# A change to a kernel

A Trainium2 kernel in Tile for eight cores. Each change is traced through the code before it is run; then its result is given, and at the end why.

## The inputs

From the reference program:

~~~python
kernel_name = 'mk_conv_seq_d2_conv_nchw512_0b164e'
~~~

The reference program's inputs, by name, type and shape, before any split over the cores:

~~~text
x: bfloat16 [8, 512, 32, 32]
L0_conv_gn_gamma: bfloat16 [512]
L0_conv_gn_beta: bfloat16 [512]
L0_conv_wq: bfloat16 [512, 512]
L0_conv_bq: bfloat16 [512]
L0_conv_wk: bfloat16 [512, 512]
L0_conv_bk: bfloat16 [512]
L0_conv_wv: bfloat16 [512, 512]
L0_conv_bv: bfloat16 [512]
L0_conv_wo: bfloat16 [512, 512]
L0_conv_bo: bfloat16 [512]
L0_conv_ln_gamma: bfloat16 [512]
L0_conv_ln_beta: bfloat16 [512]
L1_conv_gn_scale: bfloat16 [512]
L1_conv_gn_bias: bfloat16 [512]
L1_conv_qkv_w: bfloat16 [1536, 512]
L1_conv_qkv_b: bfloat16 [1536]
L1_conv_proj_w: bfloat16 [512, 512]
L1_conv_proj_b: bfloat16 [512]
~~~

## The kernel

This version passes the check below.

~~~python
import math
from collections import deque
import concourse.bass as bass
from concourse import mybir
from concourse.kernels.custom_comms.operand import get_peer_info
from concourse.libnrt import PhysicalAddress, logical_to_physical_core_id
from concourse.masks import make_identity
BF = mybir.dt.bfloat16
F32 = mybir.dt.float32
ALU = mybir.AluOpType
AF = mybir.ActivationFunctionType
ENG = mybir.EngineType
P = 128
C = 512
T = 1024
NT = C // P
RMIN, RMAX = math.exp(-64.0), math.exp(40.0)
GROUPS = [list(range(8))]
def _rsqrt(nc, small, dst, src):
    lnv = small.tile([P, dst.shape[1]], F32, name="lnv", bufs=4)
    nc.scalar.activation(out=lnv[:], in_=src, func=AF.Ln)
    nc.scalar.activation(out=dst, in_=lnv[:], func=AF.Exp, scale=-0.5)
def _mean_e2(nc, small, me, stats, ct, nchunk):
    mv = small.tile([P, 2], F32, name="mv", bufs=4)
    nc.vector.bn_aggr(out=mv[:], in_=stats[:, ct, 0:nchunk, :])
    nc.vector.tensor_copy(out=me[:, 0, ct:ct + 1], in_=mv[:, 0:1])
    nc.vector.scalar_tensor_tensor(out=me[:, 1, ct:ct + 1], in0=mv[:, 0:1], scalar=mv[:, 0:1], in1=mv[:, 1:2],
                                   op0=ALU.mult, op1=ALU.add)
def _gn_coef(nc, small, pg, gamma, beta):
    mu = small.tile([P, NT], F32, name="mu")
    nc.vector.tensor_copy(out=mu[:], in_=pg[:, 0, :])
    m2 = small.tile([P, NT], F32, name="m2")
    nc.vector.tensor_tensor(out=m2[:], in0=pg[:, 0, :], in1=mu[:], op=ALU.mult)
    ve = small.tile([P, NT], F32, name="ve")
    nc.vector.scalar_tensor_tensor(out=ve[:], in0=pg[:, 1, :], scalar=1e-5, in1=m2[:], op0=ALU.add, op1=ALU.subtract)
    rs = small.tile([P, NT], F32, name="rs")
    _rsqrt(nc, small, rs[:], ve[:])
    a = small.tile([P, NT], F32, name="ga")
    nc.vector.tensor_tensor(out=a[:], in0=rs[:], in1=gamma, op=ALU.mult)
    t = small.tile([P, NT], F32, name="gt")
    nc.vector.tensor_tensor(out=t[:], in0=mu[:], in1=a[:], op=ALU.mult)
    b = small.tile([P, NT], F32, name="gb")
    nc.vector.tensor_tensor(out=b[:], in0=beta, in1=t[:], op=ALU.subtract)
    return a, b
def input_shard_spec():
    return {}
def kernel(tc, ins, outs):
    nc = tc.nc
    out = outs[0]
    with tc.sbuf_pool(name="const", bufs=1) as const:
        with (
            tc.sbuf_pool(name="work", bufs=1) as work,
            tc.sbuf_pool(name="pp", bufs=9) as pp,
            tc.sbuf_pool(name="small", bufs=3) as small,
            tc.psum_pool(name="spool", bufs=3) as spool,
            tc.psum_pool(name="apool", bufs=1) as apool,
            tc.psum_pool(name="mpool", bufs=1) as mpool,
            tc.manual_schedule(engines={ENG.PE, ENG.Activation, ENG.Pool, ENG.DVE}),
        ):
            unsafe, shared = _emit(tc, nc, ins, out, const, work, pp, small, spool, apool, mpool)
        flag = nc.values_load(unsafe[0:1, 0:1], min_val=0, max_val=1)
        with tc.If(flag > 0):
            _careful(tc, nc, ins, out, *shared)
def _careful(tc, nc, ins, out, wT, cvec, cvec4, ident, gmat, e0, bo_row):
    xin = ins["x"].rearrange("b (ct p) h w -> b p ct (h w)", p=P)
    ov = out.rearrange("b (m p) h w -> b p m (h w)", p=P)
    with (
        tc.sbuf_pool(name="cwork", bufs=1) as work,
        tc.sbuf_pool(name="csmall", bufs=2) as small,
        tc.psum_pool(name="cs", bufs=2) as spool,
        tc.psum_pool(name="ct", bufs=1) as tpool,
        tc.psum_pool(name="ca", bufs=1) as apool,
        tc.psum_pool(name="cm", bufs=1) as mpool,
        tc.For_i(0, 8) as bi,
    ):
        xb = work.tile([P, NT, T], BF, name="cxb")
        nc.sync.dma_start(out=xb[:], in_=xin[bass.ds(bi, 1)].rearrange("b p ct t -> (b p) ct t"))
        x1 = work.tile([P, NT, T], BF, name="cx1")
        xn = work.tile([P, NT, T], BF, name="cxn")
        qt = work.tile([P, NT, T], BF, name="cqt")
        kt = work.tile([P, NT, T], BF, name="ckt")
        v = work.tile([P, 8, C], BF, name="cv")
        ctxT = work.tile([P, NT, T], BF, name="cctxT")
        o = work.tile([P, NT, T], BF, name="co")
        def layer(src, w, gamma, beta, biasq, biask, biasv, scale):
            stats = small.tile([P, NT, 2, 6], F32, name="cstats")
            me = small.tile([P, 2, NT], F32, name="cme")
            for ct in range(NT):
                for j in range(2):
                    nc.vector.bn_stats(out=stats[:, ct, j, :], in_=src[:, ct, j * 512:(j + 1) * 512])
                _mean_e2(nc, small, me, stats, ct, 2)
            pg = mpool.tile([P, 2, NT], F32, name="m")
            nc.tensor.matmul(pg[:], gmat[:].rearrange("p a b -> p (a b)"), me[:], start=True, stop=True)
            a, b = _gn_coef(nc, small, pg, gamma, beta)
            for ct in range(NT):
                nc.vector.tensor_scalar(out=xn[:, ct, :], in0=src[:, ct, :], scalar1=a[:, ct:ct + 1], scalar2=b[:, ct:ct + 1],
                                        op0=ALU.mult, op1=ALU.add)
            for dst, name, bias in ((qt, "q", biasq), (kt, "k", biask)):
                for p in range(NT):
                    ps = spool.tile([P, T], F32, name="cS")
                    for h in range(2):
                        for ct in range(NT):
                            nc.tensor.matmul(ps[:, h * 512:(h + 1) * 512], wT[name + w][:, ct, p * P:(p + 1) * P],
                                             xn[:, ct, h * 512:(h + 1) * 512], start=ct == 0, stop=ct == NT - 1)
                    nc.scalar.activation(out=dst[:, p, :], in_=ps[:], func=AF.Identity, bias=bias(p))
            for k in range(8):
                ps = mpool.tile([P, C], F32, name="m")
                for ct in range(NT):
                    nc.tensor.matmul(ps[:], xn[:, ct, k * P:(k + 1) * P], wT["v" + w][:, ct, :], start=ct == 0, stop=ct == NT - 1)
                nc.vector.tensor_copy(out=v[:, k, :], in_=ps[:])
            for t in range(8):
                pc = apool.tile([P, 8, 64], F32, name="cA")
                den = small.tile([P, 8, 1], F32, name="cden")
                for hd in range(8):
                    p, r = hd // 2, slice(hd % 2 * 64, hd % 2 * 64 + 64)
                    ps = spool.tile([P, T], F32, name="cS")
                    for h in range(2):
                        nc.tensor.matmul(ps[:, h * 512:(h + 1) * 512], qt[r, p, t * P:(t + 1) * P], kt[r, p, h * 512:(h + 1) * 512],
                                         start=True, stop=True, tile_position=(hd % 2 * 64, 0))
                    mx = small.tile([P, 1], F32, name="cmx")
                    nc.vector.tensor_reduce(out=mx[:], in_=ps[:], axis=mybir.AxisListType.X, op=ALU.max)
                    nm = small.tile([P, 1], F32, name="cnm")
                    nc.vector.tensor_scalar(out=nm[:], in0=mx[:], scalar1=-scale, scalar2=None, op0=ALU.mult)
                    pr = small.tile([P, T], BF, name="cP")
                    nc.scalar.activation(out=pr[:], in_=ps[:], func=AF.Exp, scale=scale, bias=nm[:], accum_out=den[:, hd, :])
                    pt = tpool.tile([P, 8, P], BF, name="cT")
                    for k in range(8):
                        nc.tensor.transpose(pt[:, k, :], pr[:, k * P:(k + 1) * P], ident[:])
                    prT = small.tile([P, 8, P], BF, name="cPT")
                    nc.vector.tensor_copy(out=prT[:], in_=pt[:])
                    for k in range(8):
                        nc.tensor.matmul(pc[:, hd, :], prT[:, k, :], v[:, k, hd * 64:(hd + 1) * 64],
                                         start=(k == 0 and hd == 0), stop=k == 7, skip_group_check=True)
                rd = small.tile([P, 8, 1], F32, name="crd")
                nc.vector.reciprocal(out=rd[:], in_=den[:])
                ctx = small.tile([P, 8, 64], BF, name="cctx")
                nc.vector.tensor_tensor(out=ctx[:], in0=pc[:], in1=rd[:].broadcast_to([P, 8, 64]), op=ALU.mult)
                pt = mpool.tile([P, NT, P], BF, name="m")
                for p in range(NT):
                    nc.tensor.transpose(pt[:, p, :], ctx[:, 2 * p:2 * p + 2, :].rearrange("p a b -> p (a b)"), ident[:])
                for p in range(NT):
                    nc.vector.tensor_scalar(out=ctxT[:, p, t * P:(t + 1) * P], in0=pt[:, p, :], scalar1=biasv(p), scalar2=None, op0=ALU.add)
        layer(xb, "0", cvec4("L0_conv_gn_gamma"), cvec4("L0_conv_gn_beta"), lambda p: cvec("L0_conv_bq", p),
              lambda p: cvec("L0_conv_bk", p), lambda p: cvec("L0_conv_bv", p), 64.0 ** -0.25)
        for ct in range(NT):
            nc.vector.tensor_scalar(out=xb[:, ct, :], in0=xb[:, ct, :], scalar1=cvec("L0_conv_ln_beta", ct), scalar2=None, op0=ALU.add)
        for t in range(8):
            ps = mpool.tile([P, C], F32, name="m")
            for ct in range(NT):
                nc.tensor.matmul(ps[:], ctxT[:, ct, t * P:(t + 1) * P], wT["o0"][:, ct, :], start=ct == 0, stop=False)
            nc.tensor.matmul(ps[:], e0[:], bo_row[:], start=False, stop=True)
            y = small.tile([P, C], BF, name="cy")
            st = small.tile([P, 6], F32, name="cst")
            nc.vector.bn_stats(out=st[:], in_=ps[:])
            mv = small.tile([P, 2], F32, name="cmv")
            nc.vector.bn_aggr(out=mv[:], in_=st[:])
            ve = small.tile([P, 1], F32, name="cve")
            nc.vector.tensor_scalar(out=ve[:], in0=mv[:, 1:2], scalar1=1e-5, scalar2=None, op0=ALU.add)
            rs = small.tile([P, 1], F32, name="crs")
            _rsqrt(nc, small, rs[:], ve[:])
            nc.vector.tensor_scalar(out=y[:], in0=ps[:], scalar1=mv[:, 0:1], scalar2=rs[:], op0=ALU.subtract, op1=ALU.mult)
            pt = mpool.tile([P, NT, P], BF, name="m")
            for ct in range(NT):
                nc.tensor.transpose(pt[:, ct, :], y[:, ct * P:(ct + 1) * P], ident[:])
            for ct in range(NT):
                nc.vector.scalar_tensor_tensor(out=x1[:, ct, t * P:(t + 1) * P], in0=pt[:, ct, :], scalar=cvec("L0_conv_ln_gamma", ct),
                                               in1=xb[:, ct, t * P:(t + 1) * P], op0=ALU.mult, op1=ALU.add)
        layer(x1, "1", cvec4("L1_conv_gn_scale"), cvec4("L1_conv_gn_bias"), lambda p: cvec("L1_conv_qkv_b", p),
              lambda p: cvec("L1_conv_qkv_b", 4 + p), lambda p: cvec("L1_conv_qkv_b", 8 + p), 0.125)
        for m in range(NT):
            for h in range(2):
                ps = mpool.tile([P, C], F32, name="m")
                for ct in range(NT):
                    nc.tensor.matmul(ps[:], wT["o1"][:, ct, m * P:(m + 1) * P], ctxT[:, ct, h * 512:(h + 1) * 512],
                                     start=ct == 0, stop=ct == NT - 1)
                nc.vector.scalar_tensor_tensor(out=o[:, m, h * 512:(h + 1) * 512], in0=ps[:], scalar=cvec("L1_conv_proj_b", m),
                                               in1=x1[:, m, h * 512:(h + 1) * 512], op0=ALU.add, op1=ALU.add)
        nc.sync.dma_start(out=ov[bass.ds(bi, 1)].rearrange("b p m t -> (b p) m t"), in_=o[:])
class Work:
    def __init__(self):
        self.items = []
        self.done = {}
        self.later = []
        self.g = 0
    def push(self, keys, fn, cost, deps=()):
        self.items.append((keys, fn, cost, [d if isinstance(d, tuple) and isinstance(d[1], int) and isinstance(d[0], tuple) else (d, 1) for d in deps]))
    def run(self, item, queued=True):
        if queued:
            self.items.remove(item)
        for key, _ in item[3]:
            self.need(key)
        item[1]()
        for key in item[0]:
            self.done[key] = self.g
    def need(self, key):
        while key not in self.done:
            item = next((i for i in self.items if key in i[0]), None)
            assert item is not None, key
            self.run(item)
    def fill(self, most):
        for item in self.items:
            if item[2] <= most and all(k in self.done and self.done[k] + d <= self.g for k, d in item[3]):
                self.run(item)
                return item[2]
        return 0.0
    def flush(self):
        due = [fn for g, fn in self.later if g <= self.g]
        self.later = [(g, fn) for g, fn in self.later if g > self.g]
        for fn in due:
            fn()
    def drain_before(self, t0):
        for item in list(self.items):
            if item in self.items and item[0][0][-1] != t0:
                self.run(item)
JOBS = [(p, t0, 256) for t0 in (0, 256, 512) for p in range(4)]
JOBS += [(p, t0, 128) for t0 in (768, 896) for p in range(4)]
LAST = 896
RANGES = [(0, 256), (256, 512), (512, 768), (768, 896), (896, 1024)]
def _job_start(t):
    return t // 2 * 256 if t < 6 else t * P
def _emit(tc, nc, ins, out, const, work, pp, small, spool, apool, mpool):
    xb = work.tile([P, NT, T], BF, name="xb")
    pid = nc.sync.partition_id()
    xin = ins["x"].rearrange("b (ct p) h w -> b ct p (h w)", p=P)
    for ct in range(NT):
        nc.sync.dma_start(out=xb[:, ct, :], in_=xin[bass.ds(pid, 1), ct].rearrange("b p t -> (b p) t"))
    wsrc = [
        ("q0", ins["L0_conv_wq"], 0), ("k0", ins["L0_conv_wk"], 0), ("v0", ins["L0_conv_wv"], 0), ("o0", ins["L0_conv_wo"], 0),
        ("q1", ins["L1_conv_qkv_w"], 0), ("k1", ins["L1_conv_qkv_w"], C), ("v1", ins["L1_conv_qkv_w"], 2 * C),
        ("o1", ins["L1_conv_proj_w"], 0),
    ]
    wT = {}
    for name, src, r0 in wsrc:
        wT[name] = const.tile([P, NT, C], BF, name="wT_" + name)
        for ct in range(NT):
            nc.sync.dma_start_transpose(out=wT[name][:, ct, :], in_=src[r0:r0 + C, ct * P:(ct + 1) * P])
    rows = [
        ("L0_conv_gn_gamma", 4), ("L0_conv_gn_beta", 4), ("L0_conv_bq", 4), ("L0_conv_bk", 4),
        ("L0_conv_bv", 4), ("L0_conv_ln_gamma", 4), ("L0_conv_ln_beta", 4),
        ("L1_conv_gn_scale", 4), ("L1_conv_gn_bias", 4), ("L1_conv_qkv_b", 12), ("L1_conv_proj_b", 4),
    ]
    nrow = sum(n for _, n in rows)
    vrows = [const.tile([16, P], BF, name="vrow0"), const.tile([nrow - 16, P], BF, name="vrow1")]
    col = {}
    r0 = 0
    nc.scalar.preload_act_table_set("natural_log_exp_and_others")
    ident = const.tile([P, P], BF, name="ident")
    make_identity(nc, ident[:])
    gmat = const.tile([P, 8, 16], F32, name="gmat")
    nc.gpsimd.memset(gmat[:], 1.0 / 16.0)
    nc.gpsimd.affine_select(out=gmat[:], in_=gmat[:], compare_op=ALU.is_ge, fill=0.0, base=0,
                            pattern=[[-16, 8], [0, 16]], channel_multiplier=1)
    nc.gpsimd.affine_select(out=gmat[:], in_=gmat[:], compare_op=ALU.is_ge, fill=0.0, base=15,
                            pattern=[[16, 8], [0, 16]], channel_multiplier=-1)
    for i, (name, n) in enumerate(rows):
        eng, part, off = (nc.scalar, vrows[0], 0) if i < 4 else (nc.gpsimd, vrows[1], 16)
        eng.dma_start(out=part[r0 - off:r0 - off + n, :], in_=ins[name].rearrange("(n p) -> n p", p=P))
        col[name] = r0
        r0 += n
    bo_row = const.tile([P, C], BF, name="bo_row")
    nc.vector.memset(bo_row[:], 0.0)
    nc.gpsimd.dma_start(out=bo_row[0:1, :], in_=ins["L0_conv_bo"].rearrange("(a n) -> a n", a=1))
    e0 = const.tile([P, P], BF, name="e0")
    nc.vector.memset(e0[:], 0.0)
    nc.vector.memset(e0[0:1, :], 1.0)
    gsum = const.tile([P, 8, 16], F32, name="gsum")
    nc.vector.tensor_scalar(out=gsum[:], in0=gmat[:], scalar1=1.0 / T, scalar2=None, op0=ALU.mult)
    cols = const.tile([P, nrow], F32, name="cols")
    def cvec(name, i):
        return cols[:, col[name] + i:col[name] + i + 1]
    def cvec4(name, off=0):
        return cols[:, col[name] + off:col[name] + off + 4]
    def ps_big():
        return spool.tile([P, 2, 512], F32, name="S")
    def ps_misc(shape, dt=F32):
        return mpool.tile(shape, dt, name="m")
    def warm(n):
        ps = ps_big()
        for i in range(n):
            nc.tensor.matmul(ps[:, i % 2, :], ident[:], bo_zero[:], start=True, stop=True)
    def load_cols(part):
        c0, n = (0, 16) if part == 0 else (16, nrow - 16)
        psv = ps_misc([P, n], BF)
        nc.tensor.transpose(psv[:], vrows[part][:], ident[0:n, 0:n])
        nc.vector.tensor_copy(out=cols[:, c0:c0 + n], in_=psv[:])
    def apply_gn(src, dst, a, b):
        for h in range(2):
            s, d = slice(h * 512, h * 512 + 512), dst[h]
            for ct in range(NT):
                if ct == 3:
                    nc.scalar.activation(out=d[:, ct, :], in_=src[:, ct, s], func=AF.Identity, scale=a[:, ct:ct + 1], bias=b[:, ct:ct + 1])
                else:
                    nc.vector.tensor_scalar(out=d[:, ct, :], in0=src[:, ct, s], scalar1=a[:, ct:ct + 1], scalar2=b[:, ct:ct + 1],
                                            op0=ALU.mult, op1=ALU.add)
    qk_tiles = {(n, p, h): work.tile([P, 512], BF, name=f"{n}t{p}{h}") for n in "qk" for p in range(NT) for h in range(2)}
    vx = [work.tile([P, 2, 8, 65], BF, name=f"vx{i}") for i in range(4)]
    for i in range(4):
        nc.vector.memset(vx[i][:, :, :, 64:65], 1.0)
    ctxT = {(p, t0): work.tile([P, nt], BF, name=f"ctxT{p}_{t0}") for p, t0, nt in JOBS}
    def ctx_cols(p, t):
        t0 = _job_start(t)
        return ctxT[p, t0][:, t * P - t0:(t + 1) * P - t0]
    rall = work.tile([P, 2, 64], F32, name="rall")
    mhalf = const.tile([P, 1], F32, name="mhalf")
    nc.vector.memset(mhalf[:], -0.5)
    bo_zero = const.tile([P, C], BF, name="bo_zero")
    nc.vector.memset(bo_zero[:], 0.0)
    def run_layer(xn, w, biasq, biask, biasv, scale, on_range, tail, after_qk):
        wk = Work()
        def qk(n, p, h, ps):
            for ct in range(NT):
                nc.tensor.matmul(ps, wT[n + w][:, ct, p * P:(p + 1) * P], xn[h][:, ct, :], start=ct == 0, stop=ct == NT - 1)
        def put(n, p, h, ps, on_act):
            o, bias = qk_tiles[n, p, h][:], biasq if n == "q" else biask
            if on_act:
                nc.scalar.activation(out=o, in_=ps, func=AF.Identity, bias=bias(p))
            else:
                nc.vector.tensor_scalar(out=o, in0=ps, scalar1=bias(p), scalar2=None, op0=ALU.add)
        def qk_item(n, p, h):
            def fn():
                ps = ps_misc([P, 512])
                qk(n, p, h, ps[:])
                put(n, p, h, ps[:], False)
            return fn
        def lead_qk(n, p, h, ps, on_act):
            qk(n, p, h, ps)
            put(n, p, h, ps, on_act)
            wk.done[(n, p, h)] = -9
        def lead_v(k2):
            ps = ps_big()
            for e in range(2):
                k = 2 * k2 + e
                for ct in range(NT):
                    nc.tensor.matmul(ps[:, e, :], xn[k // 4][:, ct, k % 4 * P:(k % 4 + 1) * P], wT["v" + w][:, ct, :], start=ct == 0, stop=ct == NT - 1)
            nc.vector.tensor_copy(out=vx[k2][:, :, :, 0:64], in_=ps[:].rearrange("p e (h d) -> p e h d", d=64))
        def ctx_item(parts):
            def fn():
                nt = parts[0][3]
                ps = (spool.tile([P, 4, 512], BF, name="S")[:, 0:len(parts), 0:nt] if parts[0][2] >= 768
                      else ps_misc([P, len(parts), nt], BF)[:])
                for n, (ctx, p, t0, _) in enumerate(parts):
                    for j in range(nt // P):
                        nc.tensor.transpose(ps[:, n, j * P:(j + 1) * P], ctx[:, 2 * j:2 * j + 2, :].rearrange("p a b -> p (a b)"), ident[:])
                for n, (_, p, t0, _) in enumerate(parts):
                    nc.vector.tensor_scalar(out=ctxT[p, t0][:], in0=ps[:, n, :], scalar1=biasv(p), scalar2=None, op0=ALU.add)
            return fn
        def push_qk(n, p, h):
            wk.push([(n, p, h)], qk_item(n, p, h), 1.0)
        for key in (("q", 1, 0), ("k", 1, 0), ("k", 1, 1), ("k", 2, 0), ("q", 2, 0), ("k", 2, 1), ("q", 3, 0), ("k", 3, 0), ("k", 3, 1)):
            push_qk(*key)
        for p in range(4):
            push_qk("q", p, 1)
        units = [(p, t0, nt, u) for p, t0, nt in JOBS for u in range(nt // 64)]
        n_units = len(units)
        ptile = {}
        acc = {}
        pend = []
        def emit_s(i):
            p, t0, nt, u = units[i]
            ne = 512 // nt
            wk.need(("q", p, t0 // 512))
            wk.need(("k", p, u * ne // 4))
            s = ps_big()
            for e in range(ne):
                for h in range(2):
                    k = ne * u + e
                    nc.tensor.matmul(s[:, h, e * nt:(e + 1) * nt], qk_tiles["k", p, k // 4][h * 64:(h + 1) * 64, k % 4 * P:(k % 4 + 1) * P],
                                     qk_tiles["q", p, t0 // 512][h * 64:(h + 1) * 64, t0 % 512:t0 % 512 + nt], start=True, stop=True,
                                     tile_position=(h * 64, 0), skip_group_check=True)
            pt = pp.tile([P, 2, 512], BF, name="pt")
            nc.scalar.activation(out=pt[:], in_=s[:], func=AF.Exp, scale=scale)
            ptile[i] = pt
        def emit_av(i):
            p, t0, nt, u = units[i]
            ne, nj = 512 // nt, nt // 64
            pt = ptile.pop(i)
            if u == 0:
                acc[0] = apool.tile([P, 4, 65], F32, name="acc")
            a = acc[0]
            for e in range(ne):
                k = ne * u + e
                for j in range(nj):
                    qc, h = j // 2, j % 2
                    c0 = e * nt + qc * P
                    nc.tensor.matmul(a[:, j, :], pt[:, h, c0:c0 + P], vx[k // 2][:, k % 2, 2 * p + h, :],
                                     start=(k == 0 and j == 0), stop=(k == 7), skip_group_check=True)
            if u == nj - 1:
                c0 = sum(m // 64 for _, _, m in JOBS[:JOBS.index((p, t0, nt))])
                r = rall[:, int(w), c0:c0 + nj].rearrange("p (a b) -> p a b", b=1)
                nc.vector.reciprocal(out=r, in_=a[:, 0:nj, 64:65])
                ctx = small.tile([P, 4, 64], BF, name="ctx", bufs=8)
                nc.vector.tensor_tensor(out=ctx[:, 0:nj, :], in0=a[:, 0:nj, 0:64], in1=r.broadcast_to([P, nj, 64]), op=ALU.mult)
                pend.append((ctx, p, t0, nt))
                if sum(x[3] for x in pend) == 512 or (t0 == LAST and p >= 2):
                    wk.done[("x", p, t0)] = wk.g
                    wk.push([("c", x[1], x[2]) for x in pend], ctx_item(pend[:]), 0.1 if t0 >= 768 else 0.25, [("x", p, t0)])
                    pend.clear()
                if p == 3:
                    if t0 < LAST:
                        on_range(wk, t0, t0 + nt)
        lead_qk("q", 0, 0, ps_misc([P, 512])[:], False)
        lead_qk("k", 0, 0, apool.tile([P, 512], F32, name="acc")[:], True)
        lead_qk("k", 0, 1, ps_misc([P, 512])[:], False)
        after_qk()
        emit_s(0)
        lead_v(0)
        for k2 in range(1, 4):
            emit_s(k2)
            wk.fill(1.0)
            lead_v(k2)
        emit_s(4)
        wk.fill(1.0)
        emit_s(5)
        ns, na = 6, 0
        while ns < n_units:
            wk.g += 1
            emit_s(ns)
            emit_s(ns + 1)
            ns += 2
            wk.flush()
            wk.fill(0.1)
            cheap = wk.fill(0.3)
            if ns < 12:
                wk.fill(1.0)
            lag = 6 if ns < 20 else 4 if ns < 36 else 2
            while ns - na > lag:
                emit_av(na)
                na += 1
            if cheap < 0.3:
                wk.fill(1.0)
        wk.g += 1
        wk.need(("c", 0, LAST))
        while na < n_units:
            emit_av(na)
            na += 1
        finish = tail(wk)
        wk.need(("c", 3, LAST))
        finish()
    stats0 = work.tile([P, NT, 2, 6], F32, name="stats0")
    me0 = work.tile([P, 2, NT], F32, name="me0")
    junk = work.tile([P, T], BF, name="junk")
    junk2 = work.tile([P, 256], BF, name="junk2")
    for ct in (2,):
        nc.scalar.activation(out=junk[:], in_=xb[:, ct, :], func=AF.Identity, scale=1.0 / T, accum_out=me0[:, 0, ct:ct + 1])
        nc.scalar.activation(out=junk[:], in_=xb[:, ct, :], func=AF.Square, scale=1.0 / 32.0, accum_out=me0[:, 1, ct:ct + 1])
    for ct in (0, 1, 3):
        for j in range(2):
            nc.vector.bn_stats(out=stats0[:, ct, j, :], in_=xb[:, ct, j * 512:(j + 1) * 512])
        _mean_e2(nc, small, me0, stats0, ct, 2)
    warm(10)
    load_cols(0)
    warm(6)
    xn = [work.tile([P, NT, 512], BF, name=f"xn{h}") for h in range(2)]
    gm = gmat[:].rearrange("p a b -> p (a b)")
    gs = gsum[:].rearrange("p a b -> p (a b)")
    pg = ps_misc([P, 2, NT])
    nc.tensor.matmul(pg[:], gm, me0[:], start=True, stop=True)
    warm(6)
    apply_gn(xb, xn, *_gn_coef(nc, small, pg, cvec4("L0_conv_gn_gamma"), cvec4("L0_conv_gn_beta")))
    xres = xb
    def after_qk0():
        load_cols(1)
        for ct in range(NT):
            nc.gpsimd.tensor_scalar(out=xres[:, ct, :], in0=xb[:, ct, :], scalar1=cvec("L0_conv_ln_beta", ct), scalar2=None, op0=ALU.add)
        n = every[tlast].shape[2]
        nc.gpsimd.memset(every[tlast][:, :, n - 2:n], 1.0)
    x1 = work.tile([P, NT, T], BF, name="x1")
    me1 = [work.tile([P, 2, NT], F32, name=f"me1_{i}") for i in range(len(RANGES))]
    ys = {}
    def proj0_item(wk, t):
        def fn():
            ps = ps_misc([P, 512])
            for ct in range(NT):
                nc.tensor.matmul(ps[:], ctx_cols(ct, t), wT["o0"][:, ct, :], start=ct == 0, stop=False)
            nc.tensor.matmul(ps[:], e0[:], bo_row[:], start=False, stop=True)
            z = small.tile([P, 512], BF, name="lz", bufs=3)
            nc.scalar.copy(out=z[:], in_=ps[:])
            st = small.tile([P, 6], F32, name="lst")
            nc.vector.bn_stats(out=st[:], in_=z[:])
            mv = small.tile([P, 2], F32, name="lmv")
            nc.vector.bn_aggr(out=mv[:], in_=st[:])
            rs = small.tile([P, 1], F32, name="lrs")
            ve = small.tile([P, 1], F32, name="lve")
            nc.vector.tensor_scalar(out=ve[:], in0=mv[:, 1:2], scalar1=1e-5, scalar2=None, op0=ALU.add)
            nc.gpsimd.tensor_tensor(out=rs[:], in0=ve[:], in1=mhalf[:], op=ALU.pow)
            y = small.tile([P, 512], BF, name="ly", bufs=6)
            ys[t] = y
            wk.later.append((wk.g + 2, lambda: nc.vector.tensor_scalar(out=y[:], in0=z[:], scalar1=mv[:, 0:1], scalar2=rs[:],
                                                                       op0=ALU.subtract, op1=ALU.mult)))
        return fn
    def ln0(t0, t1, end=False):
        n = (t1 - t0) // P
        i = RANGES.index((t0, t1))
        ps = ps_misc([P, NT, t1 - t0], BF)
        for ct in range(NT):
            for j in range(n):
                nc.tensor.transpose(ps[:, ct, j * P:(j + 1) * P], ys[t0 // P + j][:, ct * P:(ct + 1) * P], ident[:])
        def scale(c):
            nc.vector.scalar_tensor_tensor(out=x1[:, c, t0:t1], in0=ps[:, c, :], scalar=cvec("L0_conv_ln_gamma", c),
                                           in1=xres[:, c, t0:t1], op0=ALU.mult, op1=ALU.add, accum_out=me1[i][:, 0, c:c + 1])
        def square(c):
            if t0 >= 512:
                nc.scalar.activation(out=junk[:, 0:t1 - t0], in_=x1[:, c, t0:t1], func=AF.Square, accum_out=me1[i][:, 1, c:c + 1])
            else:
                nc.vector.scalar_tensor_tensor(out=junk2[:, 0:t1 - t0], in0=x1[:, c, t0:t1], scalar=1.0, in1=x1[:, c, t0:t1],
                                               op0=ALU.mult, op1=ALU.mult, accum_out=me1[i][:, 1, c:c + 1])
        def total():
            if i == 1:
                nc.vector.tensor_tensor(out=me1[0][:], in0=me1[0][:], in1=me1[1][:], op=ALU.add)
        if end:
            return [f for c in range(NT) for f in (lambda c=c: scale(c), lambda c=c: square(c))]
        return [lambda c=c: scale(c) for c in range(NT)] + [lambda c=c: square(c) for c in range(NT)] + [total]
    def ln0_item(wk, t0, t1):
        def fn():
            steps = ln0(t0, t1)
            for step in steps[:NT]:
                step()
            wk.later.extend((wk.g + (9 if t0 == 512 else 1), step) for step in steps[NT:])
        return fn
    def on_range0(wk, t0, t1):
        for t in range(t0 // P, t1 // P):
            wk.push([("p", t)], proj0_item(wk, t), 1.0, [("c", p, _job_start(t)) for p in range(4)])
        for a in range(t0, t1, 256):
            b = min(a + 256, t1)
            wk.push([("l", a)], ln0_item(wk, a, b), 0.3, [(("p", t), 3) for t in range(a // P, b // P)])
    def tail0(wk):
        wk.flush()
        wk.items = [i for i in wk.items if i[0] != [("l", 768)]]
        for _, square in wk.later:
            square()
        steps = ln0(768, LAST)
        for c in range(2):
            steps[c]()
            steps[NT + c]()
        pb = ps_big()
        ps = pb[:, 0, :]
        t = LAST // P
        nc.tensor.matmul(ps, e0[:], bo_row[:], start=True, stop=False)
        for ct in range(3):
            nc.tensor.matmul(ps, ctx_cols(ct, t), wT["o0"][:, ct, :], start=False, stop=False)
        def finish():
            nc.tensor.matmul(ps, ctx_cols(3, t), wT["o0"][:, 3, :], start=False, stop=True)
            warm(6)
            for c in range(2, NT):
                steps[c]()
                steps[NT + c]()
            st = small.tile([P, 6], F32, name="lst")
            nc.vector.bn_stats(out=st[:], in_=ps)
            mv = small.tile([P, 2], F32, name="lmv")
            nc.vector.bn_aggr(out=mv[:], in_=st[:])
            ve = small.tile([P, 1], F32, name="lve")
            nc.vector.tensor_scalar(out=ve[:], in0=mv[:, 1:2], scalar1=1e-5, scalar2=None, op0=ALU.add)
            rs = small.tile([P, 1], F32, name="lrs")
            _rsqrt(nc, small, rs[:], ve[:])
            for i in (2, 3):
                nc.vector.tensor_tensor(out=me1[0][:], in0=me1[0][:], in1=me1[i][:], op=ALU.add)
            y = small.tile([P, 512], BF, name="ly", bufs=6)
            nc.vector.tensor_scalar(out=y[:], in0=ps, scalar1=mv[:, 0:1], scalar2=rs[:], op0=ALU.subtract, op1=ALU.mult)
            ys[t] = y
            for step in ln0(LAST, T, end=True):
                step()
            warm(2)
        return finish
    ranges = RANGES[:3] + [(768, 1024)]
    tlast = ranges[-1][0]
    def width(t0, t1):
        return NT * (t1 - t0) + (2 if t0 == tlast else 0)
    def tokens(t, t0, t1):
        return t[:, 0:NT * (t1 - t0)].rearrange("p (m t) -> p m t", m=NT)
    every = {t0: work.tile([P, 7, width(t0, t1)], BF, name=f"every{t0}") for t0, t1 in ranges}
    ones = const.tile([P, 1], F32, name="ones")
    nc.vector.memset(ones[:], 1.0)
    unsafe = const.tile([1, 1], mybir.dt.int32, name="unsafe")
    run_layer(xn, "0", lambda p: cvec("L0_conv_bq", p), lambda p: cvec("L0_conv_bk", p), lambda p: cvec("L0_conv_bv", p),
              64.0 ** -0.25, on_range0, tail0, after_qk0)
    xn1 = xn
    pg = ps_misc([P, 2, NT])
    nc.tensor.matmul(pg[:], gs, me1[0][:], start=True, stop=False)
    nc.tensor.matmul(pg[:], gs, me1[-1][:], start=False, stop=True)
    warm(8)
    apply_gn(x1, xn1, *_gn_coef(nc, small, pg, cvec4("L1_conv_gn_scale"), cvec4("L1_conv_gn_bias")))
    ov = out.rearrange("b (m p) h w -> b p m (h w)", p=P)
    def own_flag(o):
        hi = small.tile([P, 1], F32, name="rhi")
        lo = small.tile([P, 1], F32, name="rlo")
        nc.vector.tensor_reduce(out=hi[:], in_=rall[:].rearrange("p a b -> p (a b)"), axis=mybir.AxisListType.X, op=ALU.max)
        nc.vector.tensor_reduce(out=lo[:], in_=rall[:].rearrange("p a b -> p (a b)"), axis=mybir.AxisListType.X, op=ALU.min)
        ok = small.tile([P, 1], F32, name="rok")
        nc.vector.tensor_scalar(out=ok[:], in0=hi[:], scalar1=RMAX, scalar2=None, op0=ALU.is_le)
        n = o.shape[1]
        nc.vector.scalar_tensor_tensor(out=o[:, n - 2:n], in0=lo[:].broadcast_to([P, 2]), scalar=RMIN, in1=ok[:].broadcast_to([P, 2]),
                                       op0=ALU.is_ge, op1=ALU.mult)
    def all_flags(o):
        n = o.shape[1]
        ok7 = small.tile([P, 1], F32, name="ok7")
        nc.vector.tensor_reduce(out=ok7[:], in_=every[tlast][:, :, n - 1], axis=mybir.AxisListType.X, op=ALU.min)
        ok8 = small.tile([P, 1], F32, name="ok8")
        nc.vector.tensor_tensor(out=ok8[:], in0=ok7[:], in1=o[:, n - 1:n], op=ALU.mult)
        ps = ps_misc([1, 1])
        nc.tensor.matmul(ps[:], ok8[:], ones[:], start=True, stop=True)
        nc.vector.tensor_scalar(out=unsafe[:], in0=ps[:], scalar1=127.5, scalar2=None, op0=ALU.is_lt)
    def chip_peer(arm, rank):
        node = arm.node_id_4
        return PhysicalAddress.from_phys(logical_to_physical_core_id(arm.logical - arm.logical % 8 + rank, node), node_id=node)
    with tc.collective(replica_groups=GROUPS, shared_outs=[every[t0][:] for t0, _ in ranges], sems=len(ranges)) as cc:
        def gather(o, t0, t1):
            i = ranges.index((t0, t1))
            for arm in tc.SwitchCoreId([ENG.Pool, ENG.SP], n=256):
                rank = arm.logical % 8
                if rank == 0:
                    if i == 0:
                        cc.wait_entry_barrier(synchronizes=[every[a][:] for a, _ in ranges])
                    inc = sum(get_peer_info(chip_peer(arm, r), arm.pa).peer_dma_mask.bit_count() for r in range(1, 8))
                    cc.wait_inc(cc.sems[i], inc, acquire=[every[t0][:]])
                    nc.sync.dma_start(out=ov[0, :, :, t0:t1], in_=tokens(o, t0, t1))
                    for b in range(1, 8):
                        nc.sync.dma_start(out=ov[b, :, :, t0:t1], in_=tokens(every[t0][:, b - 1, :], t0, t1))
                else:
                    to = get_peer_info(arm.pa, chip_peer(arm, 0))
                    cc.remote_dma(every[t0][:, rank - 1, :], o[:], remote_sem=cc.sems[i], pid=to.peer_pid,
                                  routing_id=to.peer_routing_id, dma_engine_mask=to.peer_dma_mask)
        pieces = {t0: work.tile([P, width(t0, t1)], BF, name=f"o{t0}") for t0, t1 in ranges}
        def piece(t0):
            r0, r1 = next(r for r in ranges if r[0] <= t0 < r[1])
            return pieces[r0], r0, r1, tokens(pieces[r0], r0, r1)
        def proj1_item(ms, t0, t1):
            def fn():
                n = t1 - t0
                o, r0, r1, view = piece(t0)
                ps = ps_misc([P, len(ms), n])
                for i, m in enumerate(ms):
                    for ct in range(NT):
                        nc.tensor.matmul(ps[:, i, :], wT["o1"][:, ct, m * P:(m + 1) * P], ctxT[ct, t0][:], start=ct == 0, stop=ct == NT - 1)
                for i, m in enumerate(ms):
                    nc.vector.scalar_tensor_tensor(out=view[:, m, t0 - r0:t1 - r0], in0=ps[:, i, :], scalar=cvec("L1_conv_proj_b", m),
                                                   in1=x1[:, m, t0:t1], op0=ALU.add, op1=ALU.add)
                if ms[-1] == 3 and t1 == r1:
                    gather(o, r0, r1)
            return fn
        def on_range1(wk, t0, t1):
            step = 512 // (t1 - t0)
            deps = [("c", p, s) for p in range(4) for _, s, _ in JOBS if t0 <= s < t1]
            for m in range(0, NT, step):
                wk.push([("p", m, t0)], proj1_item(list(range(m, m + step)), t0, t1), 1.0, deps)
        def tail1(wk):
            wk.drain_before(LAST)
            t0, t1 = RANGES[-1]
            n = t1 - t0
            o, r0, r1, view = piece(t0)
            pb = ps_big()
            ps = pb[:].rearrange("p a (b c) -> p (a b) c", c=n)
            per = 512 // n
            for ct in range(3):
                for m in range(NT):
                    nc.tensor.matmul(ps[:, m, :], wT["o1"][:, ct, m * P:(m + 1) * P], ctxT[ct, t0][:],
                                     start=(ct == 0 and m % per == 0), stop=False, skip_group_check=True)
            def finish():
                for m in range(NT):
                    nc.tensor.matmul(ps[:, m, :], wT["o1"][:, 3, m * P:(m + 1) * P], ctxT[3, t0][:], start=False, stop=True,
                                     skip_group_check=True)
                for m in range(NT):
                    nc.vector.scalar_tensor_tensor(out=view[:, m, t0 - r0:t1 - r0], in0=ps[:, m, :], scalar=cvec("L1_conv_proj_b", m),
                                                   in1=x1[:, m, t0:t1], op0=ALU.add, op1=ALU.add)
                own_flag(o)
                gather(o, r0, r1)
                all_flags(o)
            return finish
        run_layer(xn1, "1", lambda p: cvec("L1_conv_qkv_b", p), lambda p: cvec("L1_conv_qkv_b", 4 + p),
                  lambda p: cvec("L1_conv_qkv_b", 8 + p), 0.125, on_range1, tail1, lambda: None)
    return unsafe, (wT, cvec, cvec4, ident, gmat, e0, bo_row)
~~~

## The check

Each version is built for the chip and then run in the instruction-level simulator with its race detector on. The run must end, and the outputs must be finite and agree with the reference within bounds. A version can fail by a data race, a semaphore race, a deadlock, NaN or inf, wrong values, a read of memory that it has not written, or a refusal by the build. The simulator fills memory that was never written with NaN and refuses most reads of bytes that still belong to an earlier tile. Tile gives a tile its slot at its first write; tiles of one tag take their slots in the order in which the code first writes them, while other ready work may be reordered; a deadlock over slots is found when the kernel is built.

## Change 1, to the kernel above

~~~diff
--- before.py
+++ after.py
@@ -257,6 +257,9 @@
         eng.dma_start(out=part[r0 - off:r0 - off + n, :], in_=ins[name].rearrange("(n p) -> n p", p=P))
         col[name] = r0
         r0 += n
+    pb_row = const.tile([P, C], BF, name="pb_row")
+    nc.vector.memset(pb_row[:], 0.0)
+    nc.gpsimd.dma_start(out=pb_row[0:1, :], in_=ins["L1_conv_proj_b"].rearrange("(a n) -> a n", a=1))
     bo_row = const.tile([P, C], BF, name="bo_row")
     nc.vector.memset(bo_row[:], 0.0)
     nc.gpsimd.dma_start(out=bo_row[0:1, :], in_=ins["L0_conv_bo"].rearrange("(a n) -> a n", a=1))
@@ -426,7 +429,7 @@
             while ns - na > lag:
                 emit_av(na)
                 na += 1
-            if cheap < 0.3:
+            if cheap < 0.3 and (w == "0" or ns < n_units - 4):
                 wk.fill(1.0)
         wk.g += 1
         wk.need(("c", 0, LAST))
@@ -462,8 +465,7 @@
         load_cols(1)
         for ct in range(NT):
             nc.gpsimd.tensor_scalar(out=xres[:, ct, :], in0=xb[:, ct, :], scalar1=cvec("L0_conv_ln_beta", ct), scalar2=None, op0=ALU.add)
-        n = every[tlast].shape[2]
-        nc.gpsimd.memset(every[tlast][:, :, n - 2:n], 1.0)
+        nc.gpsimd.memset(every[tlast][:, :, :, 256:258], 1.0)
     x1 = work.tile([P, NT, T], BF, name="x1")
     me1 = [work.tile([P, 2, NT], F32, name=f"me1_{i}") for i in range(len(RANGES))]
     ys = {}
@@ -563,11 +565,9 @@
         return finish
     ranges = RANGES[:3] + [(768, 1024)]
     tlast = ranges[-1][0]
-    def width(t0, t1):
-        return NT * (t1 - t0) + (2 if t0 == tlast else 0)
-    def tokens(t, t0, t1):
-        return t[:, 0:NT * (t1 - t0)].rearrange("p (m t) -> p m t", m=NT)
-    every = {t0: work.tile([P, 7, width(t0, t1)], BF, name=f"every{t0}") for t0, t1 in ranges}
+    def row(t0, t1):
+        return t1 - t0 + (2 if t0 == tlast else 0)
+    every = {t0: work.tile([P, 7, NT, row(t0, t1)], BF, name=f"every{t0}") for t0, t1 in ranges}
     ones = const.tile([P, 1], F32, name="ones")
     nc.vector.memset(ones[:], 1.0)
     unsafe = const.tile([1, 1], mybir.dt.int32, name="unsafe")
@@ -580,62 +580,72 @@
     warm(8)
     apply_gn(x1, xn1, *_gn_coef(nc, small, pg, cvec4("L1_conv_gn_scale"), cvec4("L1_conv_gn_bias")))
     ov = out.rearrange("b (m p) h w -> b p m (h w)", p=P)
-    def own_flag(o):
+    ok_most = const.tile([P, 1], F32, name="ok_most")
+    def most_flags():
+        r = rall[:].rearrange("p a b -> p (a b)")[:, 0:126]
         hi = small.tile([P, 1], F32, name="rhi")
         lo = small.tile([P, 1], F32, name="rlo")
-        nc.vector.tensor_reduce(out=hi[:], in_=rall[:].rearrange("p a b -> p (a b)"), axis=mybir.AxisListType.X, op=ALU.max)
-        nc.vector.tensor_reduce(out=lo[:], in_=rall[:].rearrange("p a b -> p (a b)"), axis=mybir.AxisListType.X, op=ALU.min)
+        nc.vector.tensor_reduce(out=hi[:], in_=r, axis=mybir.AxisListType.X, op=ALU.max)
+        nc.vector.tensor_reduce(out=lo[:], in_=r, axis=mybir.AxisListType.X, op=ALU.min)
         ok = small.tile([P, 1], F32, name="rok")
         nc.vector.tensor_scalar(out=ok[:], in0=hi[:], scalar1=RMAX, scalar2=None, op0=ALU.is_le)
-        n = o.shape[1]
-        nc.vector.scalar_tensor_tensor(out=o[:, n - 2:n], in0=lo[:].broadcast_to([P, 2]), scalar=RMIN, in1=ok[:].broadcast_to([P, 2]),
-                                       op0=ALU.is_ge, op1=ALU.mult)
+        nc.vector.scalar_tensor_tensor(out=ok_most[:], in0=lo[:], scalar=RMIN, in1=ok[:], op0=ALU.is_ge, op1=ALU.mult)
+    def own_flag(o):
+        r = rall[:, 1, 62:64]
+        ok = small.tile([P, 2], F32, name="rok2")
+        nc.vector.tensor_scalar(out=ok[:], in0=r, scalar1=RMAX, scalar2=ok_most[:], op0=ALU.is_le, op1=ALU.mult)
+        nc.vector.scalar_tensor_tensor(out=o[:, NT - 1, 256:258], in0=r, scalar=RMIN, in1=ok[:], op0=ALU.is_ge, op1=ALU.mult)
     def all_flags(o):
-        n = o.shape[1]
         ok7 = small.tile([P, 1], F32, name="ok7")
-        nc.vector.tensor_reduce(out=ok7[:], in_=every[tlast][:, :, n - 1], axis=mybir.AxisListType.X, op=ALU.min)
+        nc.vector.tensor_reduce(out=ok7[:], in_=every[tlast][:, :, NT - 1, 256:258], axis=mybir.AxisListType.XY, op=ALU.min)
         ok8 = small.tile([P, 1], F32, name="ok8")
-        nc.vector.tensor_tensor(out=ok8[:], in0=ok7[:], in1=o[:, n - 1:n], op=ALU.mult)
+        nc.vector.tensor_tensor(out=ok8[:], in0=o[:, NT - 1, 256:257], in1=o[:, NT - 1, 257:258], op=ALU.mult)
+        nc.vector.tensor_tensor(out=ok8[:], in0=ok7[:], in1=ok8[:], op=ALU.mult)
         ps = ps_misc([1, 1])
         nc.tensor.matmul(ps[:], ok8[:], ones[:], start=True, stop=True)
         nc.vector.tensor_scalar(out=unsafe[:], in0=ps[:], scalar1=127.5, scalar2=None, op0=ALU.is_lt)
     def chip_peer(arm, rank):
         node = arm.node_id_4
         return PhysicalAddress.from_phys(logical_to_physical_core_id(arm.logical - arm.logical % 8 + rank, node), node_id=node)
-    with tc.collective(replica_groups=GROUPS, shared_outs=[every[t0][:] for t0, _ in ranges], sems=len(ranges)) as cc:
-        def gather(o, t0, t1):
-            i = ranges.index((t0, t1))
+    near = range(1, 4)
+    far = range(4, 8)
+    with tc.collective(replica_groups=GROUPS, shared_outs=[every[t0][:] for t0, _ in ranges], sems=len(ranges) + 1) as cc:
+        def gather(o, t0, t1, waits):
+            dst = every[t0]
             for arm in tc.SwitchCoreId([ENG.Pool, ENG.SP], n=256):
                 rank = arm.logical % 8
                 if rank == 0:
-                    if i == 0:
+                    if t0 == 0:
                         cc.wait_entry_barrier(synchronizes=[every[a][:] for a, _ in ranges])
-                    inc = sum(get_peer_info(chip_peer(arm, r), arm.pa).peer_dma_mask.bit_count() for r in range(1, 8))
-                    cc.wait_inc(cc.sems[i], inc, acquire=[every[t0][:]])
-                    nc.sync.dma_start(out=ov[0, :, :, t0:t1], in_=tokens(o, t0, t1))
+                    nc.sync.dma_start(out=ov[0, :, :, t0:t1], in_=o[:, :, 0:t1 - t0])
+                    for sem, ranks in waits:
+                        inc = sum(get_peer_info(chip_peer(arm, r), arm.pa).peer_dma_mask.bit_count() for r in ranks)
+                        cc.wait_inc(cc.sems[sem], inc, acquire=[dst[:, ranks[0] - 1:ranks[-1]]])
                     for b in range(1, 8):
-                        nc.sync.dma_start(out=ov[b, :, :, t0:t1], in_=tokens(every[t0][:, b - 1, :], t0, t1))
+                        nc.sync.dma_start(out=ov[b, :, :, t0:t1], in_=dst[:, b - 1, :, 0:t1 - t0])
                 else:
                     to = get_peer_info(arm.pa, chip_peer(arm, 0))
-                    cc.remote_dma(every[t0][:, rank - 1, :], o[:], remote_sem=cc.sems[i], pid=to.peer_pid,
+                    sem = next(s for s, ranks in waits if rank in ranks)
+                    cc.remote_dma(dst[:, rank - 1], o[:], remote_sem=cc.sems[sem], pid=to.peer_pid,
                                   routing_id=to.peer_routing_id, dma_engine_mask=to.peer_dma_mask)
-        pieces = {t0: work.tile([P, width(t0, t1)], BF, name=f"o{t0}") for t0, t1 in ranges}
+        pieces = {t0: work.tile([P, NT, row(t0, t1)], BF, name=f"o{t0}") for t0, t1 in ranges}
+        nc.gpsimd.memset(pieces[tlast][:, :, 256:258], 1.0)
         def piece(t0):
             r0, r1 = next(r for r in ranges if r[0] <= t0 < r[1])
-            return pieces[r0], r0, r1, tokens(pieces[r0], r0, r1)
+            return pieces[r0], r0, r1
         def proj1_item(ms, t0, t1):
             def fn():
                 n = t1 - t0
-                o, r0, r1, view = piece(t0)
+                o, r0, r1 = piece(t0)
                 ps = ps_misc([P, len(ms), n])
                 for i, m in enumerate(ms):
                     for ct in range(NT):
                         nc.tensor.matmul(ps[:, i, :], wT["o1"][:, ct, m * P:(m + 1) * P], ctxT[ct, t0][:], start=ct == 0, stop=ct == NT - 1)
                 for i, m in enumerate(ms):
-                    nc.vector.scalar_tensor_tensor(out=view[:, m, t0 - r0:t1 - r0], in0=ps[:, i, :], scalar=cvec("L1_conv_proj_b", m),
+                    nc.vector.scalar_tensor_tensor(out=o[:, m, t0 - r0:t1 - r0], in0=ps[:, i, :], scalar=cvec("L1_conv_proj_b", m),
                                                    in1=x1[:, m, t0:t1], op0=ALU.add, op1=ALU.add)
                 if ms[-1] == 3 and t1 == r1:
-                    gather(o, r0, r1)
+                    gather(o, r0, r1, [(ranges.index((r0, r1)), range(1, 8))])
             return fn
         def on_range1(wk, t0, t1):
             step = 512 // (t1 - t0)
@@ -644,25 +654,30 @@
                 wk.push([("p", m, t0)], proj1_item(list(range(m, m + step)), t0, t1), 1.0, deps)
         def tail1(wk):
             wk.drain_before(LAST)
+            most_flags()
             t0, t1 = RANGES[-1]
             n = t1 - t0
-            o, r0, r1, view = piece(t0)
-            pb = ps_big()
-            ps = pb[:].rearrange("p a (b c) -> p (a b) c", c=n)
-            per = 512 // n
-            for ct in range(3):
-                for m in range(NT):
-                    nc.tensor.matmul(ps[:, m, :], wT["o1"][:, ct, m * P:(m + 1) * P], ctxT[ct, t0][:],
-                                     start=(ct == 0 and m % per == 0), stop=False, skip_group_check=True)
+            o, r0, r1 = piece(t0)
+            halves = [ps_big()[:, 0, 0:2 * n].rearrange("p (a b) -> p a b", b=n) for _ in range(2)]
+            for h, ps in enumerate(halves):
+                for i in range(2):
+                    m = 2 * h + i
+                    nc.tensor.matmul(ps[:, i, :], ident[:], x1[:, m, t0:t1], start=i == 0, stop=False, skip_group_check=True)
+                    nc.tensor.matmul(ps[:, i, :], pb_row[:, m * P:(m + 1) * P], e0[:], start=False, stop=False, skip_group_check=True)
+                    for ct in range(3):
+                        nc.tensor.matmul(ps[:, i, :], wT["o1"][:, ct, m * P:(m + 1) * P], ctxT[ct, t0][:],
+                                         start=False, stop=False, skip_group_check=True)
             def finish():
-                for m in range(NT):
-                    nc.tensor.matmul(ps[:, m, :], wT["o1"][:, 3, m * P:(m + 1) * P], ctxT[3, t0][:], start=False, stop=True,
-                                     skip_group_check=True)
-                for m in range(NT):
-                    nc.vector.scalar_tensor_tensor(out=view[:, m, t0 - r0:t1 - r0], in0=ps[:, m, :], scalar=cvec("L1_conv_proj_b", m),
-                                                   in1=x1[:, m, t0:t1], op0=ALU.add, op1=ALU.add)
+                for h in (1, 0):
+                    for i in range(2):
+                        m = 2 * h + i
+                        nc.tensor.matmul(halves[h][:, i, :], wT["o1"][:, 3, m * P:(m + 1) * P], ctxT[3, t0][:], start=False, stop=True,
+                                         skip_group_check=True)
                 own_flag(o)
-                gather(o, r0, r1)
+                nc.scalar.copy(out=o[:, 2:4, t0 - r0:t1 - r0], in_=halves[1])
+                nc.vector.tensor_copy(out=o[:, 0:2, t0 - r0:t1 - r0], in_=halves[0])
+                n = len(ranges)
+                gather(o, r0, r1, [(n - 1, near), (n, far)])
                 all_flags(o)
             return finish
         run_layer(xn1, "1", lambda p: cvec("L1_conv_qkv_b", p), lambda p: cvec("L1_conv_qkv_b", 4 + p),
~~~

### Trace

1. Hunks in order.
 - `pb_row`: new const tile [128,512] bf16, DVE memset, Pool DMA into row 0.
 - `cheap < 0.3 and (w == "0" or ns < n_units - 4)`: which queued work runs in layer 1's last trips.
 - `every[tlast]` memset: index now `[:, :, :, 256:258]`.
 - `row` replaces `width`/`tokens`; `every` becomes [P,7,NT,row].
 - `own_flag` splits into `most_flags` (rall 0:126 into `ok_most`) and a two-column rest; `all_flags` reduces over XY.
 - `gather` takes `waits`, five semaphores, own store ahead of the waits.
 - `pieces` become [P,NT,row], with a Pool memset of the two spare columns.
 - `tail1`: residual and bias go through PE into two "S" tiles; ACT and DVE each evacuate one.

2. `pb_row`. The memset covers all 128 rows before the DMA to row 0, and Tile orders that pair as write after write. The DVE memset waits on nothing, so the Pool queue cannot stick on it. The form is that of `bo_row`: 512 elements into [1,512]. First reader is `tail1`, far later. Added space includes 1 KiB for `pb_row`, 84 bytes for `every[768]`, 12 for its piece. A rough sum (const about 37 KiB, work about 116, pp 18, small about 15) is some 20 KiB below the roughly 208 KiB usable, so the growth fits.

3. Does any use of a removed name survive? `width` and `tokens` were used in `after_qk0`, `every`, `own_flag`, `all_flags`, `gather`, `pieces` and `piece`; each is rewritten. `view` is gone from `proj1_item` and `finish`. `piece` returns three values and both callers unpack three. `finish` assigns its own `n` only after the matmul loops, which do not read `n`; `tail1`'s `n` = 128 feeds `halves`. The names resolve.

4. Fill change. There are 12*4 + 8*2 = 64 units. The last `fill(1.0)` in layer 1 is at ns = 58; trips ns = 60, 62, 64 skip it. Could an item be lost? At ns = 58, na reaches 56, so unit 55 (p=3, t0=768) is emitted and the projection of 768..896 is pushed. Its "c" item is ready at ns = 60 through `fill(0.1)`. The projection itself is left for `wk.drain_before(LAST)`, since its key ends in 768, not 896. Any leftover 512 item runs there too, its `gather` included. At ns = 64, na = 62, so unit 61 (p=2, LAST) is done and `wk.need(("c", 0, LAST))` finds its item. Nothing is lost, and the LAST p=3 item is skipped by the drain and met by `wk.need(("c", 3, LAST))`.

5. Flag columns. `rall` is [P,2,64]; for (p=3, LAST) c0 = 62 and nj = 2, so flat columns 126:128 are the final pair. Does `most_flags` read anything unwritten? It runs in `tail`, after `while na < n_units`; layer 0 filled 0:64, layer 1 filled 64:128. All reads have writers earlier on DVE, and Tile adds the dependencies. `ok_most` is written before `own_flag` reads it as `scalar2`; an immediate beside a [P,1] fp32 operand matches what the Trainium skill's VectorE page says a scalar operand may be. Truth value: (r<=RMAX)*ok_most, then (r>=RMIN)*that, per column; `all_flags` multiplies both columns and takes the minimum over 7x2. This is equivalent to the old flag.

6. Spare columns of the last piece, since `cc.remote_dma(dst[:, rank - 1], o[:]...)` sends all [128,4,258]. Columns 256:258 of m=0..2 come from the Pool memset, m=3 from `own_flag` over it; 0:128 from `proj1_item` (768 - 768 = 0), 128:256 from `finish`. Every byte sent has a writer. On other ranks `all_flags` reads `every[tlast][:, :, 3, 256:258]`, set by the memset in `after_qk0`; `every` is bound before `run_layer` calls that function.

7. `gather`. For t0 = 0, 256, 512: waits [(0..2, range(1,8))], acquire `dst[:, 0:7]`. Last: semaphore 3 with ranks 1..3, `dst[:, 0:3]`, and semaphore 4 with ranks 4..7, `dst[:, 3:7]`. `sems=len(ranges) + 1` gives indices 0..4. Sender choice `rank in ranks` puts 1..3 on semaphore 3 and 4..7 on 4. Can a wait be met early? Each count is the sum over exactly its senders' masks, so only all increments reach it, and no semaphore serves two transfers. The seven stores follow both waits. The own store moved ahead touches only `o` and `ov[0]`, which no sender writes. Shapes [128,4,256] agree on both sides. Whether `acquire` takes a part of a shared output is decided in unseen code; `remote_dma` already took parts.

8. PSUM in `tail1`. spool 3x2 banks, apool 1, mpool 1: all 8. First writes of tag "S": s62, s63, the c(0..2, LAST) tile, half 0, half 1, then c(3, LAST). Is there a slot deadlock? Both halves stay held until `finish`, leaving one slot; c(3) takes the slot of c(0..2), whose DVE readers were issued earlier. With s62 and s63 freed by their Exp, three slots suffice. The drain's projection uses "m", and `all_flags` too, after release.

9. Written bits. Each half uses only bank 0 of its tile, 256 fp32. At i=0 the identity matmul has start=True: the bank's bits clear and columns 0:128 are overwritten. Bias and ct 0..2 accumulate. At i=1 start=False on columns 128:256 meets clear bits, so it overwrites, then accumulates, as the skill's PSUM page states. No second start occurs in the bank, and `finish` adds ct=3. The groups are columns apart, not quadrants apart, which is a safe form with one start in the bank.

10. Values. ident.T @ x1 gives x1; pb_row.T @ e0 gives proj_b[m*128+i] in every column, because e0's row 0 is ones. The sum equals the old (ps + proj_b) + x1, in fp32. x1's 896:1024 was written by layer 0's tail.

11. Evacuation. ACT copies half 1 to `o[:, 2:4, 128:256]`, DVE half 0 to `o[:, 0:2, 128:256]`: separate banks and separate SBUF columns. PE writes to half 0 while ACT reads half 1 fall in different banks. `gather` reads `o` after both by tracked dependency.

12. Forecast: the riskiest new access is the `all_flags` read of `every[tlast]` after two part-wise acquires; `acquire=[dst[:, ranks[0] - 1:ranks[-1]]]` over 0:3 and 3:7 covers all seven rows. No printed line yields a fault, so the version is expected to pass, with residual risk in builder checks that are not shown.

Verdict before the run: it passes the check (chance of passing: 83 in 100).

### Result

The version passed the check.

## Why change 1 passed

A near version read memory that it had not written, or went out of bounds:

~~~text
concourse.bass_interp.WorkerFailure: Worker process crashed during simulation: 4 (exit code 1)
Worker 4 raised RuntimeError: Attempt to read data for sbuf tensor o768_1927 (id: 240) accessed memory that's partially uninitialized
~~~

From that version to this one:

~~~diff
--- before.py
+++ after.py
@@ -630,4 +630,5 @@
                                   routing_id=to.peer_routing_id, dma_engine_mask=to.peer_dma_mask)
         pieces = {t0: work.tile([P, NT, row(t0, t1)], BF, name=f"o{t0}") for t0, t1 in ranges}
+        nc.gpsimd.memset(pieces[tlast][:, :, 256:258], 1.0)
         def piece(t0):
             r0, r1 = next(r for r in ranges if r[0] <= t0 < r[1])
~~~

Change 1 gives the last piece the shape `[P, NT, row(t0, t1)]`, that is [128,4,258], so each of the four m rows carries two spare columns: eight in all. `own_flag` writes only two of them, `o[:, NT - 1, 256:258]`. The projection writes and the final copies fill columns 0:256 only. Yet `cc.remote_dma(dst[:, rank - 1], o[:], ...)` sends the whole tile, so columns 256:258 of m = 0..2 need another writer. The line `nc.gpsimd.memset(pieces[tlast][:, :, 256:258], 1.0)` supplies it.

The near version lacks only that line. Its message names the tile `o768_1927` and "partially uninitialized", raised by worker 4. The reading instruction is not named; the remote send of `o[:]` is likely, because the other printed uses of that tile read written columns. The rule comes from the message: every byte that such a send covers must have been written, even bytes nobody uses later.

In the earlier kernel the last piece had two spare columns in total, and `own_flag` wrote both through `o[:, n - 2:n]`. The memset and `own_flag` overlap at m = 3, and Tile orders that pair, so the flag survives.

On a chip. No chip run of this version is shown, and a pass in the simulator leaves that open.

The trace in hindsight. Step 6 decided it: it counted the columns that the send covers and named the memset as the writer for m = 0..2, exactly what the near version lacked.

Step 7 is false in "The seven stores follow both waits". As called here, `cc.wait_inc` only declares a count, and of the two acquires each store waits only for the one that covers its rows: b = 1..3 for semaphore 3, b = 4..7 for semaphore 4. Step 7's "no semaphore serves two transfers" holds only if a transfer means the gather of one piece. Counted by sends it is false: semaphores 0..2 each take seven sends, semaphore 3 three and semaphore 4 four.

Step 2's sum is low: the printed tiles of `work`, pieces included, come to about 123 KiB, not 116, so the margin is nearer 14 KiB than 20. The growth still fits. Step 3 is false in its list of uses: the earlier kernel used `width` only in `every` and `pieces`, and `tokens` only in `gather` and `piece`. `after_qk0`, `own_flag` and `all_flags` used neither name, and its conclusion that the names resolve stands.

Step 7 left open whether `acquire` takes part of a shared output; the pass settles that for the simulator. Step 12 put the risk at `all_flags`, whereas the near run broke at the piece.

To carry over. When a layout change repeats spare columns per row and a DMA sends the whole tile, count every column it reads and name a writer for each, including padding that no consumer uses.
